# Output stores moved from plain sync-queue DMAs to indexed scatters on the Pool queue, with a row-index tile

A Trainium2 kernel in raw Bass, reviewed for correctness before it was run.

## The reference

~~~python
import numpy as np
import jax
import jax.numpy as jnp
def _softmax(x, axis=-1):
    return jax.nn.softmax(x, axis=axis)
def _gelu(x):
    return jax.nn.gelu(x, approximate=True)
def _silu(x):
    return jax.nn.silu(x)
def _sigmoid(x):
    return jax.nn.sigmoid(x)
def _layernorm(x, axis=-1, eps=1e-05):
    m = jnp.mean(x, axis=axis, keepdims=True)
    v = jnp.var(x, axis=axis, keepdims=True)
    return (x - m) / jnp.sqrt(v + eps)
def _scatter_add(tgt, idx, src, axis=0):
    return tgt.at[idx].add(src)
def _segment_sum(src, seg, n):
    return jax.ops.segment_sum(src, seg, n)
kernel_name = 'mk_vit_tower_d1_tok_img256_r4_34f72c'
def setup_inputs(seed: int=0):
    np.random.seed(seed)
    _w = jnp.asarray
    def _rec_inputs():
        import jax
        import jax.numpy as jnp
        _rk = jax.random.key(seed)
        x = -0.000392918 + 0.999932 * jax.random.normal(jax.random.fold_in(_rk, 1), (16, 1, 128, 512), jnp.float32)
        return x
    x = _rec_inputs()
    def _L0_tok_setup():
        import jax, jax.numpy as jnp
        import numpy as np
        PATCH = 8
        EMBED = 64
        N_MELS = 128
        N_FRAMES = 512
        BATCH = 64
        NUM_PATCHES = N_MELS // PATCH * (N_FRAMES // PATCH)
        key = jax.random.key(seed)
        k1, k2, k3, k4 = jax.random.split(key, 4)
        x = jax.random.normal(k1, (BATCH, 1, N_MELS, N_FRAMES), dtype=jnp.float32)
        W = jax.random.normal(k2, (EMBED, PATCH * PATCH), dtype=jnp.float32) * (1.0 / np.sqrt(PATCH * PATCH))
        b = jax.random.normal(k3, (EMBED,), dtype=jnp.float32) * 0.01
        pos_embed = jax.random.normal(k4, (1, NUM_PATCHES, EMBED), dtype=jnp.float32) * 0.02
        return {'x': x, 'W': W, 'b': b, 'pos_embed': pos_embed}
    _L0_tok_all = _L0_tok_setup()
    _L0_tok_in = {k: v for k, v in _L0_tok_all.items() if k in ('W', 'b', 'pos_embed')}
    del _L0_tok_all
    def _L0_attn_setup():
        import jax, jax.numpy as jnp
        import numpy as np
        IN_C = 64
        KEY_C = 64
        VAL_C = 64
        HEADS = 8
        key = jax.random.key(seed)
        ks = jax.random.split(key, 9)
        s = 0.02
        return {'x': jax.random.normal(ks[0], (4, 2048, IN_C), dtype=jnp.float32), 'Wk': jax.random.normal(ks[1], (KEY_C, IN_C), dtype=jnp.float32) * s, 'bk': jax.random.normal(ks[2], (KEY_C,), dtype=jnp.float32) * s, 'Wq': jax.random.normal(ks[3], (KEY_C, IN_C), dtype=jnp.float32) * s, 'bq': jax.random.normal(ks[4], (KEY_C,), dtype=jnp.float32) * s, 'Wv': jax.random.normal(ks[5], (VAL_C, IN_C), dtype=jnp.float32) * s, 'bv': jax.random.normal(ks[6], (VAL_C,), dtype=jnp.float32) * s, 'Wr': jax.random.normal(ks[7], (IN_C, VAL_C), dtype=jnp.float32) * s, 'br': jax.random.normal(ks[8], (IN_C,), dtype=jnp.float32) * s}
    _L0_attn_all = _L0_attn_setup()
    _L0_attn_in = {k: v for k, v in _L0_attn_all.items() if k in ('Wk', 'bk', 'Wq', 'bq', 'Wv', 'bv', 'Wr', 'br')}
    del _L0_attn_all
    def _L0_ffn_setup():
        import jax, jax.numpy as jnp
        import numpy as np
        D_MODEL = 64
        N_EXPERTS = 16
        HIDDEN = 128
        SCALE = 0.02
        key = jax.random.key(seed)
        ks = jax.random.split(key, 5)
        x = jax.random.normal(ks[0], (4, 2048, D_MODEL), dtype=jnp.float32)
        gate_w = jax.random.normal(ks[1], (D_MODEL, N_EXPERTS), dtype=jnp.float32) * SCALE
        gate_b = jnp.zeros((N_EXPERTS,), dtype=jnp.float32)
        w1 = jax.random.normal(ks[2], (N_EXPERTS, D_MODEL, HIDDEN), dtype=jnp.float32) * SCALE
        w2 = jax.random.normal(ks[3], (N_EXPERTS, D_MODEL, HIDDEN), dtype=jnp.float32) * SCALE
        w3 = jax.random.normal(ks[4], (N_EXPERTS, HIDDEN, D_MODEL), dtype=jnp.float32) * SCALE
        return {'x': x, 'gate_w': gate_w, 'gate_b': gate_b, 'w1': w1, 'w2': w2, 'w3': w3}
    _L0_ffn_all = _L0_ffn_setup()
    _L0_ffn_in = {k: v for k, v in _L0_ffn_all.items() if k in ('gate_w', 'gate_b', 'w1', 'w2', 'w3')}
    del _L0_ffn_all
    return {'x': x, 'L0_tok_W': _L0_tok_in['W'], 'L0_tok_b': _L0_tok_in['b'], 'L0_tok_pos_embed': _L0_tok_in['pos_embed'], 'L0_attn_Wk': _L0_attn_in['Wk'], 'L0_attn_bk': _L0_attn_in['bk'], 'L0_attn_Wq': _L0_attn_in['Wq'], 'L0_attn_bq': _L0_attn_in['bq'], 'L0_attn_Wv': _L0_attn_in['Wv'], 'L0_attn_bv': _L0_attn_in['bv'], 'L0_attn_Wr': _L0_attn_in['Wr'], 'L0_attn_br': _L0_attn_in['br'], 'L0_ffn_gate_w': _L0_ffn_in['gate_w'], 'L0_ffn_gate_b': _L0_ffn_in['gate_b'], 'L0_ffn_w1': _L0_ffn_in['w1'], 'L0_ffn_w2': _L0_ffn_in['w2'], 'L0_ffn_w3': _L0_ffn_in['w3']}
def reference(x, L0_tok_W, L0_tok_b, L0_tok_pos_embed, L0_attn_Wk, L0_attn_bk, L0_attn_Wq, L0_attn_bq, L0_attn_Wv, L0_attn_bv, L0_attn_Wr, L0_attn_br, L0_ffn_gate_w, L0_ffn_gate_b, L0_ffn_w1, L0_ffn_w2, L0_ffn_w3):
    import jax
    import jax.numpy as jnp
    def _L0_tok_ref(x, W, b, pos_embed):
        import jax, jax.numpy as jnp
        import numpy as np
        PATCH = 8
        EMBED = 64
        N_MELS = 128
        N_FRAMES = 512
        BATCH = 64
        NUM_PATCHES = N_MELS // PATCH * (N_FRAMES // PATCH)
        B = x.shape[0]
        mp, fp = (N_MELS // PATCH, N_FRAMES // PATCH)
        xs = x[:, 0]
        patches = xs.reshape(B, mp, PATCH, fp, PATCH).transpose(0, 1, 3, 2, 4).reshape(B, mp * fp, PATCH * PATCH)
        emb = jnp.einsum('bnk,ek->bne', patches, W) + b
        return emb + pos_embed
    def _L0_attn_ref(x, Wk, bk, Wq, bq, Wv, bv, Wr, br):
        import jax, jax.numpy as jnp
        import numpy as np
        IN_C = 64
        KEY_C = 64
        VAL_C = 64
        HEADS = 8
        n, N, c = x.shape
        xi = x.reshape(n, c, N)
        K = jnp.einsum('oc,ncs->nos', Wk, xi) + bk[None, :, None]
        Q = jnp.einsum('oc,ncs->nos', Wq, xi) + bq[None, :, None]
        V = jnp.einsum('oc,ncs->nos', Wv, xi) + bv[None, :, None]
        dk = KEY_C // HEADS
        dv = VAL_C // HEADS
        Kh = K.reshape(n, HEADS, dk, N)
        Qh = Q.reshape(n, HEADS, dk, N)
        Vh = V.reshape(n, HEADS, dv, N)
        Kh = jax.nn.softmax(Kh, axis=3)
        Qh = jax.nn.softmax(Qh, axis=2)
        ctx = jnp.einsum('nhks,nhvs->nhkv', Kh, Vh)
        att = jnp.einsum('nhkv,nhks->nhvs', ctx, Qh)
        agg = att.reshape(n, VAL_C, N)
        rep = jnp.einsum('ov,nvs->nos', Wr, agg) + br[None, :, None]
        out = rep + xi
        return jnp.transpose(out, (0, 2, 1))
    def _L0_ffn_ref(x, gate_w, gate_b, w1, w2, w3):
        import jax, jax.numpy as jnp
        import numpy as np
        D_MODEL = 64
        N_EXPERTS = 16
        HIDDEN = 128
        SCALE = 0.02
        n_experts = w1.shape[0]
        logits = jnp.einsum('bsd,de->bse', x, gate_w) + gate_b
        probs = jax.nn.softmax(logits, axis=-1)
        top_probs, top_idx = jax.lax.top_k(probs, 2)
        top_probs = top_probs / jnp.sum(top_probs, axis=-1, keepdims=True)
        dispatch = jnp.sum(jax.nn.one_hot(top_idx, n_experts, dtype=x.dtype) * top_probs[..., None], axis=-2)
        h1 = jnp.einsum('bsd,edh->bseh', x, w1)
        h2 = jnp.einsum('bsd,edh->bseh', x, w2)
        hidden = jax.nn.silu(h1) * h2
        expert_out = jnp.einsum('bseh,eho->bseo', hidden, w3)
        return jnp.einsum('bseo,bse->bso', expert_out, dispatch)
    h = _L0_tok_ref(x, L0_tok_W, L0_tok_b, L0_tok_pos_embed)
    h = h + _L0_attn_ref(_layernorm(h, axis=-1), L0_attn_Wk, L0_attn_bk, L0_attn_Wq, L0_attn_bq, L0_attn_Wv, L0_attn_bv, L0_attn_Wr, L0_attn_br)
    h = h + _L0_ffn_ref(_layernorm(h, axis=-1), L0_ffn_gate_w, L0_ffn_gate_b, L0_ffn_w1, L0_ffn_w2, L0_ffn_w3)
    return h
_drawn_inputs = setup_inputs
def setup_inputs(seed=0):
    import zlib
    import numpy as np
    out = dict(_drawn_inputs(seed))
    spreads = {'L0_ffn_gate_b': (0.0, 0.8)}
    factors = {'L0_tok_b': 6.007,
     'L0_tok_pos_embed': 2.849,
     'L0_attn_Wk': 8.0,
     'L0_attn_bk': 8.0,
     'L0_attn_Wq': 8.0,
     'L0_attn_bq': 8.0,
     'L0_attn_Wv': 8.0,
     'L0_attn_bv': 8.0,
     'L0_attn_Wr': 8.0,
     'L0_attn_br': 4.265,
     'L0_ffn_gate_w': 8.0,
     'L0_ffn_w1': 8.0,
     'L0_ffn_w2': 8.0,
     'L0_ffn_w3': 8.0}
    for name, (base, spread) in spreads.items():
        noise = np.random.default_rng([zlib.crc32(name.encode()), seed]).standard_normal(out[name].shape)
        drawn = base * np.exp(spread * noise) if base else spread * noise
        out[name] = jnp.asarray(drawn.astype(out[name].dtype))
    for name, factor in factors.items():
        out[name] = (out[name] * factor).astype(out[name].dtype)
    return out
~~~

## The kernel before

This version passed the check below.

Parts that the change does not touch are left out, as marked.

~~~python
from contextlib import ExitStack
import concourse.bass as bass
from concourse import mybir
F32 = mybir.dt.float32
F32R = mybir.dt.float32r
U32 = mybir.dt.uint32
ACT = mybir.ActivationFunctionType
ALU = mybir.AluOpType
AX_X = mybir.AxisListType.X
P = 128
IMAGES, MELS, FRAMES = 16, 128, 512
PATCH = 8
E = 64
MP, FP = MELS // PATCH, FRAMES // PATCH
TOKENS = MP * FP
ROWS = TOKENS // E
HEAD = 8
EXPERTS, HIDDEN = 16, 128
EPS = 1e-5
PAIRS = IMAGES // 2
BLOCKS = TOKENS // P
CHUNK = 512
TILES = CHUNK // P
CHUNKS = 2 * TOKENS // CHUNK
SLOTS = CHUNKS * EXPERTS
EPAIRS = EXPERTS // 2
SHIFTED = FRAMES - PATCH + 1
SILUS, HIDS, GATED = 4, 4, 4
EARLY = 2
EMBED, ADD1, ADD_BIAS = 0, (0, 1), (26, 27)
MEAN1, CENTER1, SQUARE1, VAR1, SCALE1 = (7, 9), (8, 9), (9, 11), (10, 12), (10, 11)
QKV = tuple(range(14, 22))
QKV_OUT = QKV
KPART, KTURN, KMAX, KSPREAD, KSUB = (19, 23), 26, 25, 27, (28, 29)
QMAX, QCENTER = (20, 25), (23, 24)
EXPS, KSUM, CONTEXT, CMASK, MIX, MSCALE = 31, 32, 33, 33, 35, 36
QSUM, QSCALE, QTURN = (33, 34), (33, 35), (38, 39)
ATTENDED, ADD2 = (40, 42), (40, 42)
MEAN2, CENTER2, SQUARE2, VAR2, SCALE2 = (41, 42), (41, 44), (42, 47), (45, 47), (46, 49)
ROUTE = {1: 0, 2: 16, 3: 33, 0: 51}
Z_TURN, Z_HI, Z_LO, LOGITS, LOGITS_OUT = 0, 0, 0, 3, 3
TOP, SHARES, GATES, GATES_TURN, GATES_OUT = 4, 5, 6, 8, 8
FOLD = {0: 5, 1: 5, 2: 7, 3: 12}
FINISH = {0: 5, 1: 5, 2: 7, 3: 11}
def vit_kernel(nc, x, tok_w, tok_b, pos, wk, bk, wq, bq, wv, bv, wr, br, gate_w, gate_b, w1, w2, w3, out):
    embed_dram = nc.dram_tensor("embed_scratch", (2, TOKENS, E), F32, kind="Internal").ap()
    gates_dram = nc.dram_tensor("gates_scratch", (2, EXPERTS, CHUNK), F32, kind="Internal").ap()
    with ExitStack() as ctx:
        def sb(name, shape, dt=F32):
            return ctx.enter_context(nc.sbuf_tensor(name, shape, dt))
        def bank(name):
            return ctx.enter_context(nc.psum_tensor(name, [P, 512], F32))
        def sem(name):
            return ctx.enter_context(nc.semaphore(name))
# ... lines 55 to 78 left out
        emb = sb("emb", [P, BLOCKS, 2, E])
        hx = sb("hx", [P, TOKENS])
        squares = sb("squares", [P, TOKENS])
        stats = [[sb(f"stats{n}_{k}", [P, 2 * BLOCKS]) for k in range(5)] for n in range(2)]
        qkv = sb("qkv", [P, BLOCKS, 3 * P])
# ... lines 84 to 92 left out
        mix = sb("mix", [P, P])
        qsT = sb("qsT", [P, TOKENS])
        h2 = sb("h2", [P, BLOCKS, 2, E])
        z = sb("z", [P, BLOCKS, 2, E])
        zs = [sb(f"zs{n}", [P, CHUNK], F32R) for n in range(CHUNKS)]
        residual = [sb(f"residual{n}", [P, TILES, E]) for n in range(CHUNKS)]
        logits_lo = sb("logits_lo", [P, TILES, EXPERTS])
        logits = sb("logits", [P, TILES, EXPERTS])
        top = sb("top", [P, TILES, 8])
        top_id = sb("top_id", [P, TILES, 8], U32)
        margin = sb("margin", [P, TILES])
        half_tanh = sb("half_tanh", [P, TILES])
        share = [sb(f"share{n}", [P, TILES]) for n in range(2)]
        hot = [sb(f"hot{n}", [P, TILES, EXPERTS]) for n in range(2)]
        weighted = [sb(f"weighted{n}", [P, TILES, EXPERTS]) for n in range(2)]
        gates = sb("gates", [P, TILES, EXPERTS])
        gatesT = sb("gatesT", [TILES * EXPERTS, P])
        gate_rows = [sb(f"gate_rows{n}", [P, EPAIRS, CHUNK]) for n in range(2)]
        silu = [sb(f"silu{n}", [P, CHUNK]) for n in range(SILUS)]
        hid = [sb(f"hid{n}", [P, CHUNK]) for n in range(HIDS)]
        gated = [sb(f"gated{n}", [P, CHUNK]) for n in range(GATED)]
        acc = [sb(f"acc{n}", [P, CHUNK]) for n in range(2)]
        result = [sb(f"result{n}", [P, TILES, E]) for n in range(2)]
        h1_ps = [bank(f"h1_ps{n}") for n in range(2)]
        h2_ps = [bank(f"h2_ps{n}") for n in range(2)]
        y_ps = bank("y_ps")
        tail_ps = bank("tail_ps")
        att_ps = [bank(f"att_ps{n}") for n in range(2)]
        passed = sem("passed")
        tok_w_loaded = sem("tok_w_loaded")
        embed_in = sem("embed_in")
        small_in = sem("small_in")
        experts_in = sem("experts_in")
        pool_const = sem("pool_const")
        setup_perm = sem("setup_perm")
        setup_turned = sem("setup_turned")
        setup_zero = sem("setup_zero")
        setup_done = sem("setup_done")
        positions_ready = sem("positions_ready")
        split_hi = sem("split_hi")
        experts_hi = sem("experts_hi")
# ... lines 134 to 186 left out
        shares_ready = sem("shares_ready")
        hot_ready = sem("hot_ready")
        weighted_ready = sem("weighted_ready")
        gates_ready = sem("gates_ready")
        gates_turned = sem("gates_turned")
        gatesT_ready = sem("gatesT_ready")
        gates_stored = sem("gates_stored")
        early_rows_in = [sem(f"early_rows_in{n}") for n in range(2)]
        gate_rows_in = [sem(f"gate_rows_in{n}") for n in range(2)]
        h1_done = sem("h1_done")
        h2_done = sem("h2_done")
        silu_done = sem("silu_done")
        hid_done = sem("hid_done")
        y_done = sem("y_done")
        gated_done = sem("gated_done")
        acc_done = sem("acc_done")
        folded = sem("folded")
        result_ready = sem("result_ready")
        result_out = [sem(f"result_out{n}") for n in range(2)]
        EMBED_DMAS = 1 + 1
        SMALL_DMAS = 8 + 1 + 6 + 2 + 1
        block = ctx.enter_context(nc.Block())
        def reuse(eng, last_use, count):
            if not isinstance(count, int) or count > 0:
                eng.wait_ge(last_use, count)
        def lone_wait(eng, signal, count):
            eng.wait_ge(signal, count)
            eng.sem_inc(passed, 1)
        def before(m, c):
            return (m, c - 1) if c else (m - 1, CHUNKS - 1)
        def projected(m, k):
            c, e = divmod(k, EXPERTS)
            if e % 2 == 0:
                return None
            if e >= 3:
                return m, c, (e - 3) // 2
            started = c > 0 or not isinstance(m, int) or m > 0
            return (*before(m, c), EPAIRS - 1) if started else None
        def place(c):
            t0 = c % (CHUNKS // 2) * TILES
            return c // (CHUNKS // 2), slice(t0, t0 + TILES)
        def split(m, c):
            return CHUNKS * m + (1, 3, 2, 4)[c]
        def uses(m, c):
            return CHUNKS // 2 * m + c // 2 + 1
        def for_slots(eng, attend, experts):
            for k in range(SLOTS):
                attend(0, k)
            for k in range(SLOTS):
                experts(0, k)
                attend(1, k)
            with eng.Fori(1, PAIRS - 1) as m:
                for k in range(SLOTS):
                    experts(m, k)
                    attend(m + 1, k)
            for k in range(SLOTS):
                experts(PAIRS - 1, k)
        def for_routes(m, k, route):
            for c in range(1, CHUNKS):
# ... lines 246 to 248 left out
        def _(sp):
            def load_rows(m):
                for b in range(2):
                    for i in range(PATCH):
                        row = x[2 * m + b, 0, i, :]
                        src = bass.AP(tensor=row.tensor, offset=row.offset,
                                      ap=[[1, PATCH], [PATCH * FRAMES, MP], [1, SHIFTED]])
                        p0 = b * E + i * PATCH
                        sp.dma_start(rows[p0:p0 + PATCH, :, 0:SHIFTED], src).then_inc(rows_in, 16)
            def spread_gates(m, c):
                n, ring = CHUNKS * m + c, c % 2
                lone_wait(sp, gatesT_ready, n + 1)
                sp.dma_start(gates_dram[ring].rearrange("e (t s) -> t e s", s=P),
                             gatesT[:, :]).then_inc(gates_stored, 16)
                lone_wait(sp, gates_stored, 16 * (n + 1))
                if not isinstance(n, int) or n > 1:
                    lone_wait(sp, gated_done, EPAIRS * (n - 1))
                for qs, rows_loaded in ((slice(0, EARLY), early_rows_in), (slice(EARLY, EPAIRS), gate_rows_in)):
                    for half in range(2):
                        src = gates_dram[ring].rearrange("(q a) t -> a q t", a=2)[half, qs]
                        sp.dma_start(gate_rows[ring][half * E:(half + 1) * E, qs, :],
                                     src.partition_broadcast(E)).then_inc(rows_loaded[ring], 16)
            def store(m, c):
                b, blocks = place(c)
                lone_wait(sp, result_ready, CHUNKS * m + c + 1)
                dst = out[2 * m + b, blocks.start * P:blocks.stop * P, :].rearrange("(t s) e -> s t e", s=P)
                sp.dma_start(dst, result[c % 2][:, :, :]).then_inc(result_out[c % 2], 16)
            def store_embedding(m):
                if not isinstance(m, int) or m > 0:
                    lone_wait(sp, attended, 2 * m)
                for u in range(2):
                    lone_wait(sp, emb_ready, 4 * m + 2 * u + 2)
                    for b in range(2):
                        dst = embed_dram[b, u * CHUNK:(u + 1) * CHUNK, :].rearrange("(t s) e -> s t e", s=P)
                        sp.dma_start(dst, emb[:, u * TILES:(u + 1) * TILES, b, :]).then_inc(emb_stored, 16)
            def load_channels(m):
                lone_wait(sp, emb_stored, 64 * (m + 1))
                for b in range(2):
                    sp.dma_start(hx[b * E:(b + 1) * E, :],
                                 embed_dram[b].rearrange("(c r) e -> c (r e)", r=ROWS)).then_inc(hx_in, 16)
            def pair(m, first, rows_left, pairs_left):
                if pairs_left:
                    store_embedding(m + 1)
                    load_channels(m + 1)
                if not first:
                    store(m - 1, 3)
                spread_gates(m, 1)
                if rows_left:
                    load_rows(m + 2)
                store(m, 0)
                spread_gates(m, 2)
                store(m, 1)
                spread_gates(m, 3)
                if pairs_left:
                    spread_gates(m + 1, 0)
                store(m, 2)
            def small(dst, src, loaded=small_in):
                sp.dma_start(dst, src).then_inc(loaded, 16)
            for d in range(2):
                small(tok_w_in[:, d, :], tok_w, tok_w_loaded)
            load_rows(0)
            small(emb_bias[:, :], tok_b.partition_broadcast(P), embed_in)
            small(pos_tok[:, :, :], pos[0].rearrange("(t s) e -> s t e", s=P), embed_in)
            for n, w in enumerate((wq, wk, wv, wr)):
                for d in range(2):
                    small(proj_in[:, n, d, :], w)
            store_embedding(0)
            for n, bias in enumerate((bq, bk, bv)):
                for d in range(2):
                    small(qkv_bias[:, n, d, :], bias.partition_broadcast(P))
            small(out_bias[:, :], br.partition_broadcast(P))
            load_channels(0)
            for d in range(2):
                small(gate_in[d * E:(d + 1) * E, :], gate_w)
            small(gate_bias[:, :], gate_b.partition_broadcast(P))
            for ring, w in enumerate((w1, w2)):
                for d in range(2):
                    raw = gate_rows[ring][d * E:(d + 1) * E, 0:4, :].rearrange("p a (b h) -> p (a b) h", h=HIDDEN)
                    sp.dma_start(raw, w.rearrange("e d h -> d e h")).then_inc(experts_in, 16)
            sp.dma_start(w3_sb[:, :, :], w3.rearrange("e h d -> h e d")).then_inc(experts_in, 16)
            load_rows(1)
            sp.wait_ge(experts_ready, 2)
            spread_gates(0, 0)
            pair(0, True, True, True)
            with sp.Fori(1, PAIRS - 2) as m:
                pair(m, False, True, True)
            pair(PAIRS - 2, False, False, True)
            pair(PAIRS - 1, False, False, False)
            store(PAIRS - 1, 3)
            for n in range(2):
                sp.wait_ge(result_out[n], 16 * PAIRS * CHUNKS // 2)
        @block.gpsimd
        def _(pool):
            gp = nc.gpsimd
            gp.memset(ident[:, :], 0.0).then_inc(pool_const, 1)
            gp.memset(fold[:, :], 0.0).then_inc(pool_const, 1)
            gp.memset(head_mask[:, :], 1.0).then_inc(pool_const, 1)
            gp.memset(ones[:, :], 1.0).then_inc(pool_const, 1)
            gp.memset(minus_half[:, :], -0.5).then_inc(pool_const, 1)
            gp.iota(expert_id[:, :], [[1, EXPERTS]], base=0, channel_multiplier=0,
                    allow_small_or_imprecise_dtypes=True).then_inc(pool_const, 1)
            pool.wait_ge(pool_const, 6)
            gp.affine_select(out=ident[:, :], in_=ident[:, :], compare_op=ALU.not_equal, fill=1.0,
                             base=0, pattern=[[-1, P]], channel_multiplier=1).then_inc(pool_const, 1)
            gp.affine_select(out=fold[:, :], in_=fold[:, :], compare_op=ALU.not_equal, fill=1.0,
                             base=0, pattern=[[-1, E]], channel_multiplier=1).then_inc(pool_const, 1)
            hm = head_mask[:, :].rearrange("p (g j) -> p g j", j=HEAD)
            gp.affine_select(out=hm, in_=hm, compare_op=ALU.is_ge, fill=0.0,
                             base=0, pattern=[[-HEAD, P // HEAD], [0, HEAD]], channel_multiplier=1).then_inc(pool_const, 1)
            pool.wait_ge(pool_const, 9)
            gp.affine_select(out=fold[:, :], in_=fold[:, :], compare_op=ALU.not_equal, fill=1.0,
                             base=-E, pattern=[[-1, E]], channel_multiplier=1).then_inc(pool_const, 1)
            gp.affine_select(out=hm, in_=hm, compare_op=ALU.is_ge, fill=0.0,
                             base=HEAD - 1, pattern=[[HEAD, P // HEAD], [0, HEAD]], channel_multiplier=-1).then_inc(pool_const, 1)
            hx_groups = hx[:, :].rearrange("p (g e) -> p g e", e=E)
            emb_groups = emb[:, :, :, :].rearrange("p t b e -> p (t b) e")
            h2_groups = h2[:, :, :, :].rearrange("p t b e -> p (t b) e")
            z_groups = z[:, :, :, :].rearrange("p t b e -> p (t b) e")
            q_heads = qkv[:, :, 0:P].rearrange("p t (g j) -> p t g j", j=HEAD)
            def norm_center(ln, m, u, dst, src):
                half = slice(u * BLOCKS, (u + 1) * BLOCKS)
                pool.wait_ge(mean_ready[ln], 2 * m + u + 1)
                mean = stats[ln][1][:, half].unsqueeze(2).broadcast_to([P, BLOCKS, E])
                gp.tensor_tensor(dst[:, half], src[:, half], mean, ALU.subtract).then_inc(centered[ln], 1)
            def norm_scale(ln, m, u, data):
                half = slice(u * BLOCKS, (u + 1) * BLOCKS)
                pool.wait_ge(var_ready[ln], 2 * m + u + 1)
                gp.tensor_tensor(stats[ln][4][:, half], stats[ln][3][:, half], minus_half[:, :],
                                 ALU.pow).then_inc(rstd_ready[ln], 1)
                pool.wait_ge(rstd_ready[ln], 2 * m + u + 1)
                rstd = stats[ln][4][:, half].unsqueeze(2).broadcast_to([P, BLOCKS, E])
                gp.tensor_tensor(data[:, half], data[:, half], rstd, ALU.mult).then_inc(normed[ln], 1)
            def attend(m, k):
                if k in CENTER1:
                    norm_center(0, m, CENTER1.index(k), hx_groups, hx_groups)
                if k in ADD_BIAS:
                    u = ADD_BIAS.index(k)
                    half = slice(u * BLOCKS, (u + 1) * BLOCKS)
                    if isinstance(m, int) and m == 0:
                        pool.wait_ge(small_in, 16 * SMALL_DMAS)
                    pool.wait_ge(emb_stored, 64 * (m + 1))
                    gp.tensor_tensor(emb_groups[:, half], emb_groups[:, half],
                                     out_bias[:, :].unsqueeze(1).broadcast_to([P, BLOCKS, E]), ALU.add).then_inc(bias_added, 1)
                if k in SCALE1:
                    norm_scale(0, m, SCALE1.index(k), hx_groups)
                if k in QKV_OUT and QKV_OUT.index(k) % 2 == 0:
                    t = QKV_OUT.index(k)
                    if isinstance(m, int) and m == 0 and t == 0:
                        pool.wait_ge(small_in, 16 * SMALL_DMAS)
                    pool.wait_ge(qkv_copied, BLOCKS // 2 * m + t // 2 + 1)
                    gp.tensor_tensor(qkv[:, t, :], qkv[:, t, :], qkv_bias[:, :, :, :].rearrange("p n d e -> p (n d e)"),
                                     ALU.add).then_inc(qkv_even, 1)
                for slots, signal, per_head, done in ((QCENTER, qmax_ready, qmax, q_shifted), (QSCALE, qinv_ready, qinv, q_ready)):
                    if k in slots:
                        u = slots.index(k)
                        half = slice(u * TILES, (u + 1) * TILES)
                        pool.wait_ge(signal, 2 * m + u + 1)
                        gp.tensor_tensor(q_heads[:, half], q_heads[:, half],
                                         per_head[:, half, :].unsqueeze(3).broadcast_to([P, TILES, P // HEAD, HEAD]),
                                         ALU.subtract if slots is QCENTER else ALU.mult).then_inc(done, 1)
                if k == KSUM:
                    pool.wait_ge(k_exp, m + 1)
                    reuse(pool, mix_ps_ready, m)
                    gp.tensor_tensor(ksum[:, :, :], qkv[:, 0:TILES, P:2 * P], qkv[:, TILES:BLOCKS, P:2 * P],
                                     ALU.add).then_inc(ksum_ready, 1)
                    pool.wait_ge(ksum_ready, 3 * m + 1)
                    gp.tensor_tensor(ksum[:, 0:2, :], ksum[:, 0:2, :], ksum[:, 2:4, :], ALU.add).then_inc(ksum_ready, 1)
                    pool.wait_ge(ksum_ready, 3 * m + 2)
                    gp.tensor_tensor(ksum[:, 0, :], ksum[:, 0, :], ksum[:, 1, :], ALU.add).then_inc(ksum_ready, 1)
                if k in CENTER2:
                    reuse(pool, z_turned, 2 * m)
                    norm_center(1, m, CENTER2.index(k), z_groups, h2_groups)
                if k in SCALE2:
                    norm_scale(1, m, SCALE2.index(k), z_groups)
            def accumulate(m, c, q):
                n = CHUNKS * m + c
                pool.wait_ge(gated_done, EPAIRS * n + q + 1)
                if q > 1:
                    pool.wait_ge(acc_done, (EPAIRS - 1) * n + q - 1)
                gp.tensor_tensor(acc[c % 2][:, :], acc[c % 2][:, :], gated[q % GATED][:, :],
                                 ALU.add).then_inc(acc_done, 1)
            def experts(m, k):
                at = projected(m, k)
                if at and at[2] > 0:
                    accumulate(*at)
            for_slots(pool, attend, experts)
            accumulate(PAIRS - 1, CHUNKS - 1, EPAIRS - 1)
        @block.scalar
        def _(act):
            sc = nc.scalar
            def route(m, c, step):
                n = CHUNKS * m + c
                b, blocks = place(c)
                if step == Z_HI:
                    if c < CHUNKS // 2:
                        act.wait_ge(z_turned, 2 * m + c + 1)
                        for i in range(2):
                            reuse(act, h2_done, EXPERTS * (n + 2 * i - CHUNKS + 1) if not isinstance(m, int) or m > 0 else 0)
                            img = slice(i * E, (i + 1) * E)
                            sc.activation(zs[c + 2 * i][img, :], tail_ps[img, :], ACT.Copy).then_inc(z_hi, 1)
                    reuse(act, result_ready, n - CHUNKS + 1)
                    sc.activation(residual[c][:, :, :], h2[:, blocks, b, :], ACT.Copy).then_inc(residual_kept, 1)
                if step == SHARES:
                    act.wait_ge(margin_ready, n + 1)
                    reuse(act, shares_ready, 2 * n)
                    sc.activation(half_tanh[:, :], margin[:, :], ACT.Tanh, scale=0.5).then_inc(tanh_ready, 1)
                if step == GATES_OUT:
                    act.wait_ge(gates_turned, n + 1)
                    reuse(act, gates_stored, 16 * n)
                    sc.activation(gatesT[:, :], tail_ps[0:TILES * EXPERTS, 0:P], ACT.Copy).then_inc(gatesT_ready, 1)
            def attend(m, k):
                if k in SQUARE1:
                    u = SQUARE1.index(k)
                    half = slice(u * CHUNK, (u + 1) * CHUNK)
                    act.wait_ge(centered[0], 2 * m + u + 1)
                    reuse(act, sq_sum_done[1], 2 * (m - 1) + u + 1 if not isinstance(m, int) or m > 0 else 0)
                    sc.activation(squares[:, half], hx[:, half], ACT.Square).then_inc(squared[0], 1)
                if k in QKV_OUT and QKV_OUT.index(k) % 2 == 0:
                    t = QKV_OUT.index(k)
                    act.wait_ge(qkv_ps_ready, BLOCKS * m + t + 1)
                    reuse(act, q_turned, 2 * m)
                    sc.activation(qkv[:, t, :], att_ps[0][:, 0:3 * P], ACT.Copy).then_inc(qkv_copied, 1)
                if k == EXPS:
# ... lines 472 to 475 left out
                if k in QTURN:
                    u = QTURN.index(k)
                    act.wait_ge(q_turned, 2 * m + u + 1)
                    reuse(act, attended, 2 * m)
                    sc.activation(qsT[:, u * CHUNK:(u + 1) * CHUNK], att_ps[u][:, :], ACT.Copy).then_inc(qsT_ready, 1)
                if k in SQUARE2:
# ... lines 482 to 488 left out
            def experts(m, k):
                g = SLOTS * m + k
                act.wait_ge(h1_done, g + 1)
                reuse(act, hid_done, g - SILUS + 1)
                sc.activation(silu[k % SILUS][:, :], h1_ps[k % 2][:, :], ACT.Silu).then_inc(silu_done, 1)
                for_routes(m, k, route)
            def attend_first(m, k):
                if isinstance(m, int) and m == 0 and k == KMAX:
                    act.wait_ge(experts_in, 16 * 5)
                    for raw, hi in zip(gate_rows, (w1_hi, w2_hi)):
# ... lines 499 to 503 left out
        def _(dve):
# ... lines 505 to 519 left out
            ve.tensor_tensor(pos_tok[:, :, :], pos_tok[:, :, :],
                             emb_bias[:, :].unsqueeze(1).broadcast_to([P, BLOCKS, E]), ALU.add).then_inc(positions_ready, 1)
            def setup_rest():
                dve.wait_ge(small_in, 16 * SMALL_DMAS)
# ... lines 524 to 537 left out
            def norm_sum(ln, m, u, data):
                half = slice(u * BLOCKS, (u + 1) * BLOCKS)
                ve.tensor_reduce(stats[ln][0][:, half], data[:, half], AX_X, ALU.add).then_inc(sum_done[ln], 1)
                dve.wait_ge(sum_done[ln], 2 * m + u + 1)
                ve.tensor_scalar(stats[ln][1][:, half], stats[ln][0][:, half], 1.0 / E, None, ALU.mult).then_inc(mean_ready[ln], 1)
            def norm_var(ln, m, u):
                half = slice(u * BLOCKS, (u + 1) * BLOCKS)
                dve.wait_ge(squared[ln], 2 * m + u + 1)
                ve.tensor_reduce(stats[ln][2][:, half], squares[:, u * CHUNK:(u + 1) * CHUNK].rearrange("p (g e) -> p g e", e=E),
                                 AX_X, ALU.add).then_inc(sq_sum_done[ln], 1)
                dve.wait_ge(sq_sum_done[ln], 2 * m + u + 1)
                ve.tensor_scalar(stats[ln][3][:, half], stats[ln][2][:, half], 1.0 / E, EPS,
                                 ALU.mult, ALU.add).then_inc(var_ready[ln], 1)
            def wait_qkv(m, u):
                dve.wait_ge(qkv_even, BLOCKS // 2 * m + TILES // 2 * (u + 1))
                dve.wait_ge(qkv_odd, BLOCKS // 2 * m + TILES // 2 * (u + 1))
            def attend(m, k):
                if k in ADD1:
# ... lines 556 to 561 left out
                    for b in range(2):
                        ve.tensor_tensor(emb[:, half, b, :],
                                         att_ps[u][:, :].rearrange("p (t b e) -> p t b e", t=TILES, b=2)[:, :, b, :],
                                         pos_tok[:, half, :], ALU.add).then_inc(emb_ready, 1)
                if k in MEAN1:
                    dve.wait_ge(hx_in, 32 * (m + 1))
# ... lines 568 to 570 left out
                if k in QKV_OUT and QKV_OUT.index(k) % 2 == 1:
# ... lines 572 to 574 left out
                    ve.tensor_tensor(qkv[:, t, :], att_ps[1][:, 0:3 * P], qkv_bias[:, :, :, :].rearrange("p n d e -> p (n d e)"),
                                     ALU.add).then_inc(qkv_odd, 1)
                if k in KPART:
                    u = KPART.index(k)
# ... lines 579 to 586 left out
                if k == KMAX:
                    dve.wait_ge(kpart_turned, m + 1)
                    ve.tensor_reduce(kmax[:, :], att_ps[0][:, 0:2 * P], AX_X, ALU.max).then_inc(kmax_ready, 1)
                    dve.wait_ge(kmax_ready, m + 1)
                    ve.tensor_scalar(kdiag[:, :], ident[:, :], kmax[:, 0:1], None, ALU.mult).then_inc(kdiag_ready, 1)
                if k in KSUB:
                    u = KSUB.index(k)
# ... lines 594 to 597 left out
                if k in QSUM:
                    u = QSUM.index(k)
                    half = slice(u * TILES, (u + 1) * TILES)
                    dve.wait_ge(q_exp, m + 1)
                    ve.tensor_reduce(qsum[:, half, :], q_heads[:, half], AX_X, ALU.add).then_inc(qsum_ready, 1)
                    dve.wait_ge(qsum_ready, 2 * m + u + 1)
                    ve.reciprocal(qinv[:, half, :], qsum[:, half, :]).then_inc(qinv_ready, 1)
# ... lines 605 to 607 left out
                if k == MSCALE:
                    dve.wait_ge(mix_ps_ready, m + 1)
                    ve.reciprocal(kinv[:, :], att_ps[1][:, P:P + 1]).then_inc(kinv_ready, 1)
                    dve.wait_ge(kinv_ready, m + 1)
                    ve.tensor_scalar(mix[:, :], att_ps[1][:, 0:P], kinv[:, 0:1], None, ALU.mult).then_inc(mix_ready, 1)
                if k in ADD2:
                    u = ADD2.index(k)
                    dve.wait_ge(attended, 2 * m + u + 1)
                    dve.wait_ge(bias_added, 2 * m + u + 1)
                    reuse(dve, residual_kept, CHUNKS * m)
                    half = slice(u * TILES, (u + 1) * TILES)
                    for b in range(2):
                        ve.tensor_tensor(h2[:, half, b, :],
                                         att_ps[u][:, :].rearrange("p (t b e) -> p t b e", t=TILES, b=2)[:, :, b, :],
                                         emb[:, half, b, :], ALU.add).then_inc(h2_ready, 1)
                if k in MEAN2:
                    dve.wait_ge(h2_ready, 4 * m + 2 * MEAN2.index(k) + 2)
# ... lines 625 to 629 left out
            def route(m, c, step):
                n = CHUNKS * m + c
                if step in (Z_LO, Z_LO + 1) and c < CHUNKS // 2:
                    i = step - Z_LO
                    img, other = slice(i * E, (i + 1) * E), slice((1 - i) * E, (2 - i) * E)
# ... lines 635 to 637 left out
                if step == LOGITS_OUT:
                    dve.wait_ge(logits_ps_ready, n + 1)
                    parts = tail_ps[:, 0:TILES * 2 * EXPERTS].rearrange("p (t h e) -> p t h e", h=2, e=EXPERTS)
                    ve.tensor_tensor(logits_lo[:, :, :], parts[:, :, 1, :],
                                     gate_bias[:, :].unsqueeze(1).broadcast_to([P, TILES, EXPERTS]),
                                     ALU.add).then_inc(logits_lo_ready, 1)
                    dve.wait_ge(logits_lo_ready, n + 1)
                    ve.tensor_tensor(logits[:, :, :], parts[:, :, 0, :], logits_lo[:, :, :], ALU.add).then_inc(logits_ready, 1)
                if step == TOP:
                    lone_wait(dve, logits_ready, n + 1)
                    for j in range(TILES):
                        ve.max(top[:, j, :], logits[:, j, :]).then_inc(top_ready, 1)
                    dve.wait_ge(top_ready, TILES * (n + 1))
                    reuse(dve, tanh_ready, n)
                    ve.tensor_tensor(margin[:, :], top[:, :, 0], top[:, :, 1], ALU.subtract).then_inc(margin_ready, 1)
                    for j in range(TILES):
                        ve.max_index(top_id[:, j, :], top[:, j, :], logits[:, j, :]).then_inc(top_id_ready, 1)
                if step == SHARES:
# ... lines 656 to 661 left out
                    for r in range(2):
                        ve.tensor_scalar(share[r][:, :], half_tanh[:, :], 0.5 - r, 0.5, ALU.mult, ALU.add).then_inc(shares_ready, 1)
                if step == GATES:
                    dve.wait_ge(hot_ready, 2 * (n + 1))
# ... lines 666 to 670 left out
                    dve.wait_ge(weighted_ready, 2 * (n + 1))
                    reuse(dve, gates_turned, n)
                    ve.tensor_tensor(gates[:, :, :], weighted[0][:, :, :], weighted[1][:, :, :],
                                     ALU.add).then_inc(gates_ready, 1)
            def weigh(m, c, q):
                n = CHUNKS * m + c
                others = EPAIRS - 1
                dve.wait_ge(y_done, EPAIRS * n + q + 1)
                if q in (0, EARLY):
                    dve.wait_ge((gate_rows_in if q else early_rows_in)[c % 2], 32 * uses(m, c))
                if q == 0:
                    reuse(dve, folded, n - 1)
                    dst = acc[c % 2]
                else:
                    reuse(dve, acc_done, others * n + q - GATED if q > GATED else others * (n - 1) + min(q + GATED, q % GATED + 4))
                    dst = gated[q % GATED]
                ve.tensor_tensor(dst[:, :], y_ps[:, :], gate_rows[c % 2][:, q, :], ALU.mult).then_inc(gated_done, 1)
            def finish(m, c):
                dve.wait_ge(folded, CHUNKS * m + c + 1)
                reuse(dve, result_out[c % 2], 16 * (uses(m, c) - 1))
                ve.tensor_tensor(result[c % 2][:, :, :], tail_ps[:, 0:TILES * E].rearrange("p (t e) -> p t e", e=E),
                                 residual[c][:, :, :], ALU.add).then_inc(result_ready, 1)
            def experts(m, k):
                c, e = divmod(k, EXPERTS)
                g = SLOTS * m + k
                started = c > 0 or not isinstance(m, int) or m > 0
                dve.wait_ge(silu_done, g + 1)
                dve.wait_ge(h2_done, g + 1)
                reuse(dve, y_done, SLOTS // 2 * m + (k - HIDS) // 2 + 1)
                ve.tensor_tensor(hid[k % HIDS][:, :], silu[k % SILUS][:, :], h2_ps[k % 2][:, :], ALU.mult).then_inc(hid_done, 1)
                if at := projected(m, k):
                    weigh(*at)
                if e == FINISH[c] and started:
                    finish(*before(m, c))
                for_routes(m, k, route)
            def attend_first(m, k):
                attend(m, k)
                if isinstance(m, int) and m == 0 and k == VAR1[0]:
                    setup_rest()
                if isinstance(m, int) and m == 0 and k in (KSUB[1], QTURN[1]):
                    split_low((KSUB[1], QTURN[1]).index(k))
            for_slots(dve, attend_first, experts)
            weigh(PAIRS - 1, CHUNKS - 1, EPAIRS - 1)
            finish(PAIRS - 1, CHUNKS - 1)
        @block.tensor
        def _(pe):
# ... lines 717 to 729 left out
            def attend(m, k):
                if k == EMBED:
                    reuse(pe, h2_ready, 4 * m)
                    lone_wait(pe, rows_in, 16 * 2 * PATCH * (m + 1))
                    for t in range(BLOCKS):
                        cols = samples[:, PATCH * P * t:PATCH * (P * (t + 1) - 1) + 1:PATCH]
# ... lines 736 to 784 left out
            def route(m, c, step):
                n = CHUNKS * m + c
                b, blocks = place(c)
                if step == Z_TURN and c < CHUNKS // 2:
                    if not isinstance(n, int) or n > 0:
                        pe.wait_ge(gatesT_ready, n)
# ... lines 791 to 805 left out
                if step == GATES_TURN:
                    if c > 0:
                        reuse(pe, result_ready, n - 1)
                    lone_wait(pe, gates_ready, n + 1)
                    te.transpose(tail_ps[0:TILES * EXPERTS, 0:P], gates[:, :, :].rearrange("p t e -> p (t e)"),
                                 ident[:, :]).then_inc(gates_turned, 1)
# ... lines 812 to 855 left out
_INS = ["x", "L0_tok_W", "L0_tok_b", "L0_tok_pos_embed", "L0_attn_Wk", "L0_attn_bk", "L0_attn_Wq", "L0_attn_bq",
        "L0_attn_Wv", "L0_attn_bv", "L0_attn_Wr", "L0_attn_br", "L0_ffn_gate_w", "L0_ffn_gate_b",
        "L0_ffn_w1", "L0_ffn_w2", "L0_ffn_w3"]
def kernel(**inputs):
# ... lines 860 to 864 left out
    for name in _INS:
        a = np.ascontiguousarray(inputs[name])
        arrays[f"in_{name}"] = a
        args.append(nc.dram_tensor(f"in_{name}", a.shape, mybir.dt.from_np(a.dtype), kind="ExternalInput").ap())
    out = nc.dram_tensor("out_0", (IMAGES, TOKENS, E), F32, kind="ExternalOutput").ap()
# ... lines 870 to 873 left out
~~~

## The change

The final stores leave the sync queue, so per pair that queue only loads rows, spreads gates and moves embeddings. GpSimd instead scatters each finished 128-token block to `out`, taking destinations from `row_ids`, an iota of the pair's 2048 flat output rows. After a pair's last chunk GpSimd adds `2.0 * TOKENS` to the indices. `rows_taken` and `rows_named` order index reads and updates, and `result_out` now counts four DMAs per chunk.

~~~diff
--- before.py
+++ after.py
@@ -111,8 +111,9 @@
         silu = [sb(f"silu{n}", [P, CHUNK]) for n in range(SILUS)]
         hid = [sb(f"hid{n}", [P, CHUNK]) for n in range(HIDS)]
         gated = [sb(f"gated{n}", [P, CHUNK]) for n in range(GATED)]
         acc = [sb(f"acc{n}", [P, CHUNK]) for n in range(2)]
+        row_ids = sb("row_ids", [P, CHUNKS * TILES], U32)
         result = [sb(f"result{n}", [P, TILES, E]) for n in range(2)]
         h1_ps = [bank(f"h1_ps{n}") for n in range(2)]
         h2_ps = [bank(f"h2_ps{n}") for n in range(2)]
         y_ps = bank("y_ps")
@@ -201,8 +202,10 @@
         gated_done = sem("gated_done")
         acc_done = sem("acc_done")
         folded = sem("folded")
         result_ready = sem("result_ready")
+        rows_named = sem("rows_named")
+        rows_taken = sem("rows_taken")
         result_out = [sem(f"result_out{n}") for n in range(2)]
         EMBED_DMAS = 1 + 1
         SMALL_DMAS = 8 + 1 + 6 + 2 + 1
         block = ctx.enter_context(nc.Block())
@@ -267,13 +270,8 @@
                     for half in range(2):
                         src = gates_dram[ring].rearrange("(q a) t -> a q t", a=2)[half, qs]
                         sp.dma_start(gate_rows[ring][half * E:(half + 1) * E, qs, :],
                                      src.partition_broadcast(E)).then_inc(rows_loaded[ring], 16)
-            def store(m, c):
-                b, blocks = place(c)
-                lone_wait(sp, result_ready, CHUNKS * m + c + 1)
-                dst = out[2 * m + b, blocks.start * P:blocks.stop * P, :].rearrange("(t s) e -> s t e", s=P)
-                sp.dma_start(dst, result[c % 2][:, :, :]).then_inc(result_out[c % 2], 16)
             def store_embedding(m):
                 if not isinstance(m, int) or m > 0:
                     lone_wait(sp, attended, 2 * m)
                 for u in range(2):
@@ -289,20 +287,15 @@
             def pair(m, first, rows_left, pairs_left):
                 if pairs_left:
                     store_embedding(m + 1)
                     load_channels(m + 1)
-                if not first:
-                    store(m - 1, 3)
                 spread_gates(m, 1)
                 if rows_left:
                     load_rows(m + 2)
-                store(m, 0)
                 spread_gates(m, 2)
-                store(m, 1)
                 spread_gates(m, 3)
                 if pairs_left:
                     spread_gates(m + 1, 0)
-                store(m, 2)
             def small(dst, src, loaded=small_in):
                 sp.dma_start(dst, src).then_inc(loaded, 16)
             for d in range(2):
                 small(tok_w_in[:, d, :], tok_w, tok_w_loaded)
@@ -333,11 +326,8 @@
             with sp.Fori(1, PAIRS - 2) as m:
                 pair(m, False, True, True)
             pair(PAIRS - 2, False, False, True)
             pair(PAIRS - 1, False, False, False)
-            store(PAIRS - 1, 3)
-            for n in range(2):
-                sp.wait_ge(result_out[n], 16 * PAIRS * CHUNKS // 2)
         @block.gpsimd
         def _(pool):
             gp = nc.gpsimd
             gp.memset(ident[:, :], 0.0).then_inc(pool_const, 1)
@@ -426,14 +416,34 @@
                 if q > 1:
                     pool.wait_ge(acc_done, (EPAIRS - 1) * n + q - 1)
                 gp.tensor_tensor(acc[c % 2][:, :], acc[c % 2][:, :], gated[q % GATED][:, :],
                                  ALU.add).then_inc(acc_done, 1)
+            def store(m, c):
+                n = CHUNKS * m + c
+                pool.wait_ge(result_ready, n + 1)
+                for j in range(TILES):
+                    t = c * TILES + j
+                    gp.indirect_dma_start(out.rearrange("i n e -> (i n) e"),
+                                          bass.IndirectOffsetOnAxis(ap=row_ids[:, t:t + 1], axis=0),
+                                          result[c % 2][:, j, :], None, engine_sem=rows_taken).then_inc(result_out[c % 2], 16)
+                if c == CHUNKS - 1:
+                    pool.wait_ge(rows_taken, CHUNKS * TILES * (m + 1))
+                    gp.tensor_scalar(row_ids[:, :], row_ids[:, :], 2.0 * TOKENS, None, ALU.add).then_inc(rows_named, 1)
+                    pool.wait_ge(rows_named, m + 2)
             def experts(m, k):
+                c, e = divmod(k, EXPERTS)
                 at = projected(m, k)
                 if at and at[2] > 0:
                     accumulate(*at)
+                if e == FINISH[c] and (c > 0 or not isinstance(m, int) or m > 0):
+                    store(*before(m, c))
+            gp.iota(row_ids[:, :], [[P, CHUNKS * TILES]], base=0, channel_multiplier=1).then_inc(rows_named, 1)
+            pool.wait_ge(rows_named, 1)
             for_slots(pool, attend, experts)
             accumulate(PAIRS - 1, CHUNKS - 1, EPAIRS - 1)
+            store(PAIRS - 1, CHUNKS - 1)
+            for n in range(2):
+                pool.wait_ge(result_out[n], 16 * TILES * PAIRS * CHUNKS // 2)
         @block.scalar
         def _(act):
             sc = nc.scalar
             def route(m, c, step):
@@ -686,9 +696,9 @@
                     dst = gated[q % GATED]
                 ve.tensor_tensor(dst[:, :], y_ps[:, :], gate_rows[c % 2][:, q, :], ALU.mult).then_inc(gated_done, 1)
             def finish(m, c):
                 dve.wait_ge(folded, CHUNKS * m + c + 1)
-                reuse(dve, result_out[c % 2], 16 * (uses(m, c) - 1))
+                reuse(dve, result_out[c % 2], 16 * TILES * (uses(m, c) - 1))
                 ve.tensor_tensor(result[c % 2][:, :, :], tail_ps[:, 0:TILES * E].rearrange("p (t e) -> p t e", e=E),
                                  residual[c][:, :, :], ALU.add).then_inc(result_ready, 1)
             def experts(m, k):
                 c, e = divmod(k, EXPERTS)
~~~

## The check

The check is the build for the chip, then a run in the instruction-level simulator with its race detector on. The run must end, and the outputs must be finite and agree with the reference within bounds. The ways it can end:

A. it passes
B. a data race: two accesses to the same memory (SBUF, PSUM or DRAM) that nothing orders, a PSUM bank conflict among them
C. a semaphore race: a wait that different increments can meet, or an increment or clear that is not ordered with a wait and can change what the wait sees
D. deadlock or hang: instructions wait on each other for ever, whether the build finds the cycle, the simulator stops, or the run times out
E. NaN or inf turns up in an output or on the way
F. wrong values: finite, but they differ from the reference by more than the check allows
G. a read of memory that was never written or still holds another tile's data, or an access out of bounds
H. the build refuses the kernel: no space, an operand or instruction that the hardware rules do not allow, or a check of the builder such as low-precision accumulation
I. the chip stops the program with an error

## The review, before the run

**Indices.** The iota pattern `[[P, CHUNKS * TILES]]` with `channel_multiplier=1` gives `row_ids[p, t] = 128t + p` for t = 0..15. With `t = c * TILES + j` the row is 512c + 128j + p. The old store used image c//2, start (c%2)·512 and "(t s) e -> s t e", which is the same row. Each pair adds 2048, which is two images. The last rows used are 14336..16383 of 16384; the update after pair 7 is never used. All values stay below 2^24, so the fp32 add on U32 is exact. Rows are unique within a DMA, as the Trainium skill's page "DMA: Bandwidth & Descriptors" requires of scatters.

**`row_ids` ordering.** The iota increments `rows_named` to 1, and Pool waits for 1 before any scatter. Sixteen scatters per pair raise `rows_taken`. `pool.wait_ge(rows_taken, CHUNKS * TILES * (m + 1))` precedes the in-place add, and `rows_named >= m + 2` precedes the next scatter. In the loop `before` gives m-1, so the values are 16m and m+1, which is right. These waits are needed: the "GPSIMD Engine Reference" page says consecutive Pool instructions do not order the Q7 cores. The assumption is that `engine_sem` rises by one per scatter, once its indices have been read.

**`result` ring.** DVE writes `result[c % 2]`, and Pool waits `result_ready >= n + 1` before the four scatters. Each adds 16 to `result_out[c % 2]`. `finish` waits 64·(uses−1), exactly the sum of all earlier stores on that ring. Nothing later can have incremented it, because the next store needs this `result_ready`. The final count is 16 uses × 64 = 1024, equal to `16 * TILES * PAIRS * CHUNKS // 2`.

**Pool blocking.** Pool now stops in slots 5, 21, 39 and 59 until DVE's `finish` of the same slot.
- The fold needs the previous chunk's seven accumulations; Pool issues the last at e=1, before every store slot.
- Pool's accumulation in the store slot needs only the `weigh` that DVE runs just before `finish`.
- Of `acc_done`, `weigh` with q ≤ 4 waits only for the previous chunk's. At e=11, q is 4.
- At k=21, DVE needs the `qkv_even` adds from Pool slots 14 and 16. At k=39, it needs `bias_added` from 26 and 27 only later, at 40 and 42. At k=59, no Pool attention work remains (the last is 49).
- `FOLD[3]` is 12 while `FINISH[3]` is 11, so PE must reach slot 60 first. The gate work it shares `tail_ps` with comes from DVE slot 57 and ACT slot 59, neither needing Pool past slot 59.

No cycle found.

**Ordering lost on the sync queue.** The removed stores carried waits.
- `load_rows(m + 2)` still follows `spread_gates(m, 1)`, whose `gatesT_ready` follows a PE transpose at k=8, after EMBED at k=0.
- `gates_dram[ring]` reuse: DVE waited for the rows loaded two chunks back (k=39 for c=2, say) before making the new gates (k=57).
- `gate_rows` keeps its own `gated_done` wait.
- `store_embedding` keeps `attended`, which covers `embed_dram` and `hx`.

None of these needed the stores.

**Stores into `out`.** Four scatters per chunk, and possibly more, are in flight with no order between them. Their real rows are disjoint. A detector that charges each scatter with the whole `out.rearrange("i n e -> (i n) e")` would report a write-write race; one that resolves the indices would not.

**Build.** `row_ids` costs 64 bytes per partition; two semaphores are added. The source is [128, 64] and the offset [128, 1]. The wait before the first scatter is a plain `wait_ge` where the old store used `lone_wait`; other Pool instructions take plain register-valued waits too. This is the first Pool-queue DMA in the kernel.

**Numerics and uninitialised reads.** Values are copied unchanged; every `row_ids` element is written before use.

**Least trusted:** the indirect scatter, namely its footprint in `out` and the meaning of `engine_sem`.

Chances: A 62%, B 17%, C 3%, D 5%, E 1%, F 3%, G 2%, H 6%, I 1%.

Forecast: A.

## The result

The version failed with a data race.

~~~text
RaceCondition: Single-core race (core 0)
WRITE(row_ids) without proper synchronization with prior op READ(row_ids) that updates result_out0 to 80, but this WRITE only waited on result_out0 >= 64.
Prior Instruction I-718 :  PL DMACopy out=[dt.float32@out_0_set:[[64, 16384], [1, 64]]] in=[dt.float32@result0_set:[[256, 128], [1, 64]], dt.uint32@row_ids_set+8:[[16, 128], [1, 1]], R[Pool_last_index_716]] queue=qPoolDynamic mode=Copy oob_is_err=True cce_op=AluOpType.bypass single_packet=False ant_dge_precooked=False  update:S[result_out0]+=16 update:S[rows_taken]++1
Current Instruction I-782 :  PL TensorScalarPtr wait:S[rows_taken]>=R[Pool_tmp_779] out=[dt.uint32@row_ids_set:[[16, 128], [1, 16]]] in=[dt.uint32@row_ids_set:[[16, 128], [1, 16]], 2048] op0=AluOpType.add reverse0=False op1=AluOpType.bypass reverse1=False apply_transpose=False is_tensor_scalar_addr=False is_scalar_tensor_tensor=False is_tensor_tensor_scan=False negate_second_output=False  update:S[rows_named]++1
~~~

## The repair

A later version passed the same check. Against the failing version:

~~~diff
--- before.py
+++ after.py
@@ -198,19 +198,18 @@
         h2_done = sem("h2_done")
         silu_done = sem("silu_done")
         hid_done = sem("hid_done")
         y_done = sem("y_done")
         gated_done = sem("gated_done")
         acc_done = sem("acc_done")
         folded = sem("folded")
         result_ready = sem("result_ready")
         rows_named = sem("rows_named")
-        rows_taken = sem("rows_taken")
         result_out = [sem(f"result_out{n}") for n in range(2)]
         EMBED_DMAS = 1 + 1
         SMALL_DMAS = 8 + 1 + 6 + 2 + 1
         block = ctx.enter_context(nc.Block())
         def reuse(eng, last_use, count):
             if not isinstance(count, int) or count > 0:
                 eng.wait_ge(last_use, count)
         def lone_wait(eng, signal, count):
             eng.wait_ge(signal, count)
@@ -413,28 +412,29 @@
             def accumulate(m, c, q):
                 n = CHUNKS * m + c
                 pool.wait_ge(gated_done, EPAIRS * n + q + 1)
                 if q > 1:
                     pool.wait_ge(acc_done, (EPAIRS - 1) * n + q - 1)
                 gp.tensor_tensor(acc[c % 2][:, :], acc[c % 2][:, :], gated[q % GATED][:, :],
                                  ALU.add).then_inc(acc_done, 1)
             def store(m, c):
                 n = CHUNKS * m + c
-                pool.wait_ge(result_ready, n + 1)
+                lone_wait(pool, result_ready, n + 1)
                 for j in range(TILES):
                     t = c * TILES + j
                     gp.indirect_dma_start(out.rearrange("i n e -> (i n) e"),
                                           bass.IndirectOffsetOnAxis(ap=row_ids[:, t:t + 1], axis=0),
-                                          result[c % 2][:, j, :], None, engine_sem=rows_taken).then_inc(result_out[c % 2], 16)
+                                          result[c % 2][:, j, :], None).then_inc(result_out[c % 2], 16)
                 if c == CHUNKS - 1:
-                    pool.wait_ge(rows_taken, CHUNKS * TILES * (m + 1))
+                    for ring in range(2):
+                        lone_wait(pool, result_out[ring], 16 * TILES * CHUNKS // 2 * (m + 1))
                     gp.tensor_scalar(row_ids[:, :], row_ids[:, :], 2.0 * TOKENS, None, ALU.add).then_inc(rows_named, 1)
-                    pool.wait_ge(rows_named, m + 2)
+                    lone_wait(pool, rows_named, m + 2)
             def experts(m, k):
                 c, e = divmod(k, EXPERTS)
                 at = projected(m, k)
                 if at and at[2] > 0:
                     accumulate(*at)
                 if e == FINISH[c] and (c > 0 or not isinstance(m, int) or m > 0):
                     store(*before(m, c))
             gp.iota(row_ids[:, :], [[P, CHUNKS * TILES]], base=0, channel_multiplier=1).then_inc(rows_named, 1)
             pool.wait_ge(rows_named, 1)
~~~

## Which parts matter

Each of these was run through the same check:

- only the part of the repair at lines 422 to 422 (from `pool.wait_ge(result_ready, n + 1)`) of the failing version: failed with a data race, as before
- only the part of the repair at lines 427 to 431 (from `result[c % 2][:, j, :], None, engine_sem=rows_taken).then_inc(result_o`) of the failing version: passed the check

## Why

The fault is the guard on the in-place update of `row_ids`. `store` scatters with `engine_sem=rows_taken` and `.then_inc(result_out[c % 2], 16)`. After chunk 3 it waits only on `pool.wait_ge(rows_taken, CHUNKS * TILES * (m + 1))` before `gp.tensor_scalar(row_ids[:, :], row_ids[:, :], 2.0 * TOKENS, None, ALU.add)`. The scatter is a DMA, and `row_ids` is one of its inputs. The detector holds that read open until the scatter's update of `result_out`. It gave no credit for `rows_taken`, although the message shows both the DMA's `update:S[rows_taken]++1` and the write's wait on that semaphore.

The message can be counted out. Ring 0 carries chunks 0 and 2 of a pair, four scatters each, so chunk 0 takes `result_out0` from 0 to 64. The fifth scatter on the ring, chunk 2 with j = 0, takes it to 80. Its index column is t = 2·4 + 0 = 8, which matches `row_ids_set+8` and the unshifted `result0_set`. It is a scatter of pair 0, issued in the unrolled slot 59.

The conflicting write is the last step of `store(0, 3)`, after its scatters. That call sits in slot 5 of `experts(m, k)` inside the `Fori`, first trip m = 1, hence the wait value held in a register.

The 64 that the write is credited with is indirect. `finish(0, 2)` on DVE waits for `16 * TILES * (uses(m, c) - 1)` = 64·(2 − 1) on `result_out[0]`, then raises `result_ready`, which Pool waits for. `finish(0, 3)` gives the same 64 on ring 1. The scatters of chunks 0 and 1 are therefore ordered before the write. By this count the eight of chunks 2 and 3 are not; the tool reported the first of them.

The cure is in the part at lines 427 to 431, which passed the check alone. It drops `engine_sem` and waits on both rings: `lone_wait(pool, result_out[ring], 16 * TILES * CHUNKS // 2 * (m + 1))`, which is 128 per pair and ring. That equals the eight scatters per ring and pair issued by then, so the value is reached only when all of them have completed. Later scatters follow in Pool's own order and cannot help to meet it. This is a real completion order over the DMAs that read the indices, so it does more than quiet the check.

The same part also turns the `rows_named` wait into a `lone_wait`. That piece was not run apart from the others. The message asks only for a higher `result_out0`, so the new waits explain the pass. The `lone_wait` on `result_ready` at line 422 has nothing to do with this fault: alone, it failed as before. Deleting the declaration of `rows_taken` is clean-up, since the passing part did not include it.

The evidence does not settle at which moment `engine_sem` rises: whether it marks the end of the index read, or something earlier.

## On a chip

Nothing shown settles it. The Trainium skill's page "DMA: Bandwidth & Descriptors" has Q7 cores computing the descriptors for DMAs issued from GpSimd and names the completion semaphore as the ordering an author has, but no page says when an indirect DMA's indices have been read or when `engine_sem` fires. If it fired before that read, a scatter could pick up an index already raised by 2048 and write a row two images further on, or for pair 7 name a row past the end of `out`; if it fires after, only the checker objects.

## The review in hindsight

The step that went wrong is the sentence "The assumption is that `engine_sem` rises by one per scatter, once its indices have been read." The review stated this, did not test it, and still let the `row_ids` ordering stand as right. The count of 16 per pair was correct, but it counted a signal that no printed line shows to be the end of the DMA's read.

The code offered a check. The scatter's completion goes to `result_out`, and no Pool line waits on `result_out` before the `tensor_scalar`. The only order on it comes through `finish`, which reaches 64 per ring where 128 is needed in pair 0. Elsewhere the kernel waits for a DMA's completion before rewriting its source, as in `reuse(act, gates_stored, 16 * n)` before `gatesT` is rewritten.

The review did list "the meaning of `engine_sem`" as least trusted. The race it worked out, however, was a different one: overlapping footprints in `out`. The later version keeps the same scatter footprint and passes, so that suspicion did not come true.

## What to carry to other kernels

When a plain store becomes an indirect DMA, count the index tile as a second DMA source: whatever rewrites it must be ordered after the completion of every scatter that read it. The semaphore passed as `engine_sem` was not accepted here in place of completion. Work out the completion value that the rewrite has waited for, indirect waits included, and compare it with the total issued; here it was 64 per ring against 128.
